# A change to a kernel

A Trainium2 kernel in Tile for eight cores. Each change is traced through the code before it is run; then its result is given, and at the end why.

## The inputs

From the reference program:

~~~python
kernel_name = 'mk_seq_postln_d1_jaxref_r8_7f1e28'
_drawn_inputs = setup_float32
def setup_float32(seed: int=0):
    np.random.seed(seed)
    _w = jnp.asarray
    def _L0_attn_setup():
        import jax, jax.numpy as jnp
        import numpy as np
        HIDDEN = 256
        N_HEADS = 16
        HEAD_DIM = HIDDEN // N_HEADS
        def rotate_half(x):
            x1, x2 = jnp.split(x, 2, axis=-1)
            return jnp.concatenate([-x2, x1], axis=-1)
        key = jax.random.key(0)
        k0, k1, k2, k3, k4 = jax.random.split(key, 5)
        B, S = (1, 256)
        scale = 1.0 / np.sqrt(HIDDEN)
        return {'hidden_states': jax.random.normal(k0, (B, S, HIDDEN), dtype=jnp.float32), 'Wq': jax.random.normal(k1, (HIDDEN, HIDDEN), dtype=jnp.float32) * scale, 'Wk': jax.random.normal(k2, (HIDDEN, HIDDEN), dtype=jnp.float32) * scale, 'Wv': jax.random.normal(k3, (HIDDEN, HIDDEN), dtype=jnp.float32) * scale, 'Wo': jax.random.normal(k4, (HIDDEN, HIDDEN), dtype=jnp.float32) * scale, 'gate': jnp.zeros((1, N_HEADS, 1, 1), dtype=jnp.float32)}
    _L0_attn_in = _L0_attn_setup()
    def _L0_ffn_setup():
        import jax, jax.numpy as jnp
        import numpy as np
        B, S, H = (2, 128, 256)
        E, K, F = (8, 2, 176)
        N_SHARED = 2
        FS = F * N_SHARED
        ROUTED_SCALE = 1.0
        def _swiglu_mlp(x, wg, wu, wd):
            return jax.nn.silu(x @ wg.T) * (x @ wu.T) @ wd.T
        key = jax.random.key(0)
        ks = jax.random.split(key, 8)
        def w(k, shape, fan_in):
            return jax.random.normal(k, shape, jnp.float32) * (1.0 / np.sqrt(fan_in))
        return {'hidden_states': jax.random.normal(ks[0], (B, S, H), jnp.float32), 'gate_weight': w(ks[1], (E, H), H), 'w_gate': w(ks[2], (E, F, H), H), 'w_up': w(ks[3], (E, F, H), H), 'w_down': w(ks[4], (E, H, F), F), 'sw_gate': w(ks[5], (FS, H), H), 'sw_up': w(ks[6], (FS, H), H), 'sw_down': w(ks[7], (H, FS), FS)}
    _L0_ffn_in = _L0_ffn_setup()
    _d = {'L0_attn_hidden_states': _L0_attn_in['hidden_states'], 'L0_attn_Wq': _L0_attn_in['Wq'], 'L0_attn_Wk': _L0_attn_in['Wk'], 'L0_attn_Wv': _L0_attn_in['Wv'], 'L0_attn_Wo': _L0_attn_in['Wo'], 'L0_attn_gate': _L0_attn_in['gate'], 'L0_ffn_gate_weight': _L0_ffn_in['gate_weight'], 'L0_ffn_w_gate': _L0_ffn_in['w_gate'], 'L0_ffn_w_up': _L0_ffn_in['w_up'], 'L0_ffn_w_down': _L0_ffn_in['w_down'], 'L0_ffn_sw_gate': _L0_ffn_in['sw_gate'], 'L0_ffn_sw_up': _L0_ffn_in['sw_up'], 'L0_ffn_sw_down': _L0_ffn_in['sw_down']}
    _x0 = _d['L0_attn_hidden_states']
    _d['L0_attn_hidden_states'] = jax.random.normal(jax.random.fold_in(jax.random.key(0), 1), (4, 512, 256), dtype=_x0.dtype)
    del _x0
    return _d
def setup_float32(seed=0):
    import zlib
    import numpy as np
    out = dict(_drawn_inputs(seed))
    spreads = {'L0_attn_gate': (0.0, 0.742)}
    factors = {}
    for name, (base, spread) in spreads.items():
        noise = np.random.default_rng([zlib.crc32(name.encode()), seed]).standard_normal(out[name].shape)
        drawn = base * np.exp(spread * noise) if base else spread * noise
        out[name] = jnp.asarray(drawn.astype(out[name].dtype))
    for name, factor in factors.items():
        out[name] = (out[name] * factor).astype(out[name].dtype)
    return out
def setup_inputs():
    return {k: jnp.asarray(v).astype(jnp.bfloat16) for k, v in setup_float32(0).items()}
~~~

## The kernel

This version passes the check below.

~~~python
import numpy as np
import ml_dtypes
from concourse import bass, mybir
from concourse.libnrt import PhysicalAddress
from concourse.replica_groups import get_dma_mask_from_physical, logical_to_physical_core_id
BF = mybir.dt.bfloat16
F32 = mybir.dt.float32
AF = mybir.ActivationFunctionType
OP = mybir.AluOpType
ET = mybir.EngineType
NH, HD, H = 16, 16, 256
E, F, FS = 8, 176, 352
NT = 14
LIM = 70.0
def input_shard_spec():
    return {"L0_attn_hidden_states": (("core_a", "core_b"), None, None)}
def _bf(a):
    return np.ascontiguousarray(np.asarray(a, np.float32).astype(ml_dtypes.bfloat16))
def _constants():
    inv = 1.0 / 10000.0 ** (np.arange(0, H, 2, dtype=np.float32) / np.float32(H))
    fr = np.arange(512, dtype=np.float32)[None, :] * inv[:, None]
    cos, sin = np.cos(fr), np.sin(fr)
    rope = np.stack([cos, sin], 1)
    rope = np.concatenate([rope, rope[:, :, :256]], 2)
    sel = np.zeros((16, 11, 128), np.float32)
    for j in range(11):
        for p in range(128):
            sel[(128 * j + p) // F, j, p] = 1.0
    return _bf(rope), _bf(sel.reshape(16, -1))
def kernel(tc, ins, outs):
    nc = tc.nc
    x = ins["L0_attn_hidden_states"]
    out = outs[0]
    rope_np, sel_np = _constants()
    rope_d = nc.inline_tensor(rope_np, name="rope_tab")
    sel_d = nc.inline_tensor(sel_np, name="sel_tab")
    PE, ACT, DVE = ET.PE, ET.Activation, ET.DVE
    U32 = mybir.dt.uint32
    with (
        tc.sbuf_pool(name="sb", bufs=1) as sb,
        tc.sbuf_pool(name="wk", bufs=2) as wk,
        tc.psum_pool(name="ps", bufs=2) as ps,
    ):
        def big(name, shape, dt=F32):
            return ps.tile(shape, dt, name=name, tag="s", bufs=2)
        def side_bank(name, shape, dt=F32):
            return ps.tile(shape, dt, name=name, tag="c", bufs=2)
        def acc_bank(name, shape, dt=F32):
            return ps.tile(shape, dt, name=name, tag="pv", bufs=1)
        def y_bank(name, shape, dt=F32):
            return ps.tile(shape, dt, name=name, tag="y", bufs=1)
        T = {}
        for name, shape in (
            ("xT", [128, 2, 512]), ("xo", [128, 2, H]), ("rope", [128, 2, 512]), ("ident", [128, 128]),
            ("hmask", [128, 8, 128]), ("warm", [128, 256]), ("hm", [128, 8]), ("gt", [128, NH]), ("gwn", [8, H]),
            ("sel", [128, 11 * 128]), ("swdn", [128, 2, 384]), ("wdn", [128, 2, E, F]),
            ("va", [128, 4, NH, HD + 2]), ("cwp", [128, 2, 128]),
            ("wTg", [128, 2, E * F]), ("wTu", [128, 2, E * F]), ("wTsg", [128, 2, 384]), ("wTsu", [128, 2, 384]),
            ("nWq", [128, 2, H]), ("nWk", [128, 2, H]), ("nWv", [128, 2, H]), ("nWo", [128, 2, H]),
            ("tWq", [128, 2, H]), ("tWk", [128, 2, H]), ("tWv", [128, 2, H]),
            ("q_r", [128, 2, 256]), ("k_r", [128, 2, 512]), ("kf", [128, 2, 512]), ("qf", [128, 2, 256]),
            ("mblk", [128, 2, 144]), ("woT", [128, 2, H]), ("gwT", [128, 2, 8]), ("wdT", [128, NT, H]),
            ("kft", [128, 4, 2, 128]), ("t1", [128, 2, NH, HD]), ("x1", [128, 2, H]), ("yo", [128, 2, H]),
            ("x1T", [128, 2, 2, 128]), ("cwT", [128, 2, 128]), ("recv", [128, 2, 8, H]),
        ):
            T[name] = sb.tile(shape, BF, name=name)
        xT, xo, rope, ident, hmask, warm, hm = (T[k] for k in ("xT", "xo", "rope", "ident", "hmask", "warm", "hm"))
        q_r, k_r, va, kf, qf, mblk = (T[k] for k in ("q_r", "k_r", "va", "kf", "qf", "mblk"))
        woT, gwT, wdT, t1, x1, yo, x1T, cwT, recv, sel, cwp = (
            T[k] for k in ("woT", "gwT", "wdT", "t1", "x1", "yo", "x1T", "cwT", "recv", "sel", "cwp")
        )
        scr = sb.tile([128, 1], F32, name="scr")
        cst = sb.tile([128, 8], F32, name="cst")
        gg = sb.tile([128, 2, NH], F32, name="gg")
        ggr = sb.tile([128, NH], F32, name="ggr")
        def halves(a):
            return a.rearrange("(q p) c -> p q c", p=128)
        wd_flat = T["wdn"][:].rearrange("p c e f -> p c (e f)")
        pvs = {}
        V = {}
        qh = {}
        raws = {}
        def start():
            nc.vector.memset(warm[:].bitcast(U32), 0)
            nc.vector.memset(hm[:], 1.0)
            nc.vector.memset(ident[:], 1.0)
            nc.scalar.dma_start(out=T["nWq"][:], in_=halves(ins["L0_attn_Wq"]))
            nc.scalar.dma_start(out=T["nWk"][:], in_=halves(ins["L0_attn_Wk"]))
            nc.scalar.activation(scr[:], warm[:, 0:1], AF.Exp)
            nc.gpsimd.affine_select(
                out=ident[:], in_=ident[:], pattern=[[-1, 128]], base=0, channel_multiplier=1,
                compare_op=OP.is_equal, fill=0.0,
            )
            nc.gpsimd.affine_select(
                out=hm[:], in_=hm[:], pattern=[[-HD, 8]], base=0, channel_multiplier=1, compare_op=OP.is_ge, fill=0.0
            )
            nc.gpsimd.affine_select(
                out=hm[:], in_=hm[:], pattern=[[HD, 8]], base=HD - 1, channel_multiplier=-1, compare_op=OP.is_ge, fill=0.0
            )
            for arm in tc.SwitchCoreId([ET.SP], n=128):
                o = (arm.logical % 2) * 256
                nc.sync.dma_start_transpose(out=xT[:, :, 0:256], in_=x[0, o : o + 256, :])
                nc.sync.dma_start(out=rope[:], in_=rope_d[:, :, o : o + 512])
                nc.sync.dma_start_transpose(out=xT[:, :, 256:512], in_=x[0, 256 - o : 512 - o, :])
                nc.sync.dma_start(out=xo[:], in_=halves(x[0, o : o + 256, :]))
            nc.gpsimd.dma_start(out=T["nWv"][:], in_=halves(ins["L0_attn_Wv"]))
            nc.gpsimd.dma_start(
                out=T["gt"][:], in_=ins["L0_attn_gate"].rearrange("a h b c -> (a b c) h").to_broadcast([128, NH])
            )
            nc.gpsimd.dma_start(out=T["gwn"][:], in_=ins["L0_ffn_gate_weight"][:, :])
            nc.gpsimd.dma_start(out=T["nWo"][:], in_=halves(ins["L0_attn_Wo"]))
            nc.vector.memset(sel[:].bitcast(U32), 0)
            nc.vector.memset(T["swdn"][:, :, FS:], 0.0)
            for k in ("wTsg", "wTsu"):
                nc.vector.memset(T[k][:, :, FS:], 0.0)
            nc.vector.memset(va[:, :, :, HD + 1 : HD + 2], 1.0)
            nc.vector.memset(cst[:, 0:1], -0.5)
            nc.vector.memset(cst[:, 1:2], 1e-5)
            nc.vector.memset(cwp[:], 0.0)
            nc.vector.tensor_copy(hmask[:], hm[:].unsqueeze(2).to_broadcast([128, 8, 128]))
            nc.gpsimd.dma_start(out=sel[0:16, :], in_=sel_d[:, :])
            nc.gpsimd.dma_start(out=T["swdn"][:, :, 0:FS], in_=halves(ins["L0_ffn_sw_down"]))
            for hc in range(2):
                nc.sync.dma_start(
                    out=T["wdn"][:, hc],
                    in_=ins["L0_ffn_w_down"][:, hc * 128 : (hc + 1) * 128, :].rearrange("e p f -> p e f"),
                )
            nc.sync.dma_start_transpose(out=T["wTg"][:], in_=ins["L0_ffn_w_gate"].rearrange("e f h -> (e f) h"))
            nc.sync.dma_start_transpose(out=T["wTu"][:], in_=ins["L0_ffn_w_up"].rearrange("e f h -> (e f) h"))
            nc.sync.dma_start_transpose(out=T["wTsg"][:, :, 0:FS], in_=ins["L0_ffn_sw_gate"][:, :])
            nc.sync.dma_start_transpose(out=T["wTsu"][:, :, 0:FS], in_=ins["L0_ffn_sw_up"][:, :])
            for hc in range(2):
                nc.sync.dma_start_transpose(out=wdT[:, 0:11, hc * 128 : (hc + 1) * 128], in_=wd_flat[:, hc, :])
                nc.sync.dma_start_transpose(out=wdT[:, 11:14, hc * 128 : (hc + 1) * 128], in_=T["swdn"][:, hc, :])
            pwm = y_bank("pwm", [128, 256])
            for _ in range(10):
                nc.tensor.matmul(pwm[:], lhsT=warm[:, 0:128], rhs=warm[:], start=True, stop=True)
        def wtrans(k, eng, alloc):
            p = alloc("pw", [128, 2, H], BF)
            for oc in range(2):
                for hc in range(2):
                    nc.tensor.transpose(
                        p[:, hc, oc * 128 : (oc + 1) * 128], T["n" + k][:, oc, hc * 128 : (hc + 1) * 128], ident[:]
                    )
            eng(T["t" + k][:], p[:])
        def proj(wname, tok0, alloc):
            p = alloc("pq", [128, 2, 256])
            for dc in range(2):
                for hc in range(2):
                    nc.tensor.matmul(
                        p[:, dc, :], lhsT=T["t" + wname][:, hc, dc * 128 : (dc + 1) * 128],
                        rhs=xT[:, hc, tok0 : tok0 + 256], start=(hc == 0), stop=(hc == 1),
                    )
            raw = sb.tile([128, 2, 256], BF, name="raw%s%d" % (wname, tok0))
            nc.scalar.copy(raw[:], p[:])
            raws[wname, tok0] = raw
        def rot(wname, tok0, dst, dst0, dc):
            raw = raws[wname, tok0]
            a = wk.tile([128, 256], BF, name="ra")
            b = wk.tile([128, 256], BF, name="rb")
            nc.vector.tensor_tensor(out=a[:], in0=raw[:, dc, :], in1=rope[:, 0, tok0 : tok0 + 256], op=OP.mult)
            nc.vector.tensor_tensor(out=b[:], in0=raw[:, 1 - dc, :], in1=rope[:, 1, tok0 : tok0 + 256], op=OP.mult)
            nc.vector.tensor_tensor(
                out=dst[:, dc, dst0 : dst0 + 256], in0=a[:], in1=b[:], op=OP.add if dc else OP.subtract
            )
        def mask_q(qt, dc, h0=0, h1=8):
            if (qt, dc) not in qh:
                qh[qt, dc] = sb.tile([128, 8, 128], BF, name="qh%d%d" % (qt, dc))
            nc.vector.tensor_tensor(
                out=qh[qt, dc][:, h0:h1, :],
                in0=q_r[:, dc, qt * 128 : (qt + 1) * 128].unsqueeze(1).to_broadcast([128, h1 - h0, 128]),
                in1=hmask[:, h0:h1, :], op=OP.mult,
            )
        def values(t2, alloc):
            p = alloc("pv_", [128, 2, H])
            for i in range(2):
                tt = t2 * 2 + i
                for hc in range(2):
                    nc.tensor.matmul(
                        p[:, i, :], lhsT=xT[:, hc, tt * 128 : (tt + 1) * 128], rhs=T["tWv"][:, hc, :],
                        start=(hc == 0), stop=(hc == 1),
                    )
            nc.scalar.copy(va[:, t2 * 2 : t2 * 2 + 2, :, 0:HD], p[:].rearrange("p t (h d) -> p t h d", h=NH))
        sc, ex_ = {}, {}
        def scores(u):
            qt, j = divmod(u, 8)
            dc, h0 = j // 4, 2 * (j % 4)
            s = big("s", [128, 4, 2, 128])
            for kt in range(4):
                nc.tensor.matmul(
                    s[:, kt], lhsT=k_r[:, dc, kt * 128 : (kt + 1) * 128], rhs=qh[qt, dc][:, h0 : h0 + 2, :],
                    start=True, stop=True,
                )
            sc[u] = s
        def exps(u):
            e = wk.tile([128, 4, 2, 128], BF, name="e", bufs=4)
            nc.scalar.activation(e[:], sc.pop(u)[:], AF.Exp, scale=0.25)
            ex_[u] = e
        def pv_unit(u):
            qt, j = divmod(u, 8)
            e = ex_.pop(u)
            if qt not in pvs:
                pvs[qt] = (y_bank if qt else acc_bank)("pv%d" % qt, [128, NH, HD + 1])
            for hh in range(2):
                h = 2 * j + hh
                for kt in range(4):
                    nc.tensor.matmul(
                        pvs[qt][:, h, :], lhsT=e[:, kt, hh, :], rhs=va[:, kt, h, 0 : HD + 1], start=(kt == 0), stop=(kt == 3)
                    )
        def check_sq():
            V["sq"] = {}
            for src, n in ((q_r, 256), (k_r, 512)):
                V["sq"][n] = sb.tile([128, 2, n], BF, name="sq%d" % n)
                nc.gpsimd.tensor_tensor(out=V["sq"][n][:], in0=src[:], in1=src[:], op=OP.mult)
        def check_norm():
            pn = side_bank("pn", [128, 6, 2, 8])
            for n, t0, nt in ((256, 0, 2), (512, 2, 4)):
                for t in range(nt):
                    for dc in range(2):
                        nc.tensor.matmul(
                            pn[:, t0 + t, dc, :], lhsT=V["sq"][n][:, dc, t * 128 : (t + 1) * 128], rhs=hm[:],
                            start=True, stop=True,
                        )
            V["nmax"] = sb.tile([128, 2], BF, name="nmax")
            for i, a in enumerate((pn[:, 0:2], pn[:, 2:6])):
                nc.vector.tensor_reduce(
                    V["nmax"][:, i : i + 1], a.rearrange("p t c h -> p (t c h)"), axis=mybir.AxisListType.X, op=OP.max
                )
        def check_flag():
            pf = side_bank("pf", [1, 2, 128])
            for i in range(2):
                nc.tensor.matmul(pf[:, i, :], lhsT=V["nmax"][:, i : i + 1], rhs=ident[:], start=True, stop=True)
            top = sb.tile([1, 2], F32, name="ntop")
            flag = sb.tile([1, 1], mybir.dt.int32, name="flag")
            nc.vector.tensor_reduce(top[:], pf[:], axis=mybir.AxisListType.X, op=OP.max)
            nc.vector.tensor_scalar(
                out=flag[:], in0=top[:, 0:1], scalar1=top[:, 1:2], scalar2=16.0 * LIM * LIM, op0=OP.mult, op1=OP.is_gt
            )
            V["flag"] = flag
        def exact_softmax(qt):
            if "reg" not in V:
                V["reg"] = nc.values_load(V["flag"][:], engines=(PE, ACT, DVE), min_val=0, max_val=1)
            with tc.If(V["reg"] != 0):
                mx = wk.tile([128, NH], BF, name="fmx")
                for h in range(NH):
                    s = side_bank("fs", [128, 512])
                    nc.tensor.matmul(
                        s[:], lhsT=qh[qt, h // 8][:, h % 8, :], rhs=k_r[:, h // 8, :], start=True, stop=True
                    )
                    nc.vector.tensor_reduce(mx[:, h : h + 1], s[:], axis=mybir.AxisListType.X, op=OP.max)
                pm = side_bank("fpm", [NH, 128], BF)
                nc.tensor.transpose(pm[:], mx[:], ident[:])
                neg = wk.tile([NH, 128], BF, name="fneg")
                nc.vector.memset(neg[:], -1.0)
                mb = wk.tile([NH, NH, 128], BF, name="fmb")
                nc.vector.tensor_tensor(
                    out=mb[:], in0=pm[:].unsqueeze(1).to_broadcast([NH, NH, 128]),
                    in1=ident[0:NH, 0:NH].unsqueeze(2).to_broadcast([NH, NH, 128]), op=OP.mult,
                )
                for h0 in range(0, NH, 4):
                    dc, hh = h0 // 8, h0 % 8
                    po = side_bank("fpo", [4 * (HD + 2), 512])
                    for kt in range(4):
                        s = side_bank("fs", [128, 512])
                        nc.tensor.matmul(
                            s[:], lhsT=k_r[:, dc, kt * 128 : (kt + 1) * 128], rhs=qh[qt, dc][:, hh : hh + 4, :],
                            start=True, stop=False,
                        )
                        nc.tensor.matmul(s[:], lhsT=neg[:], rhs=mb[:, h0 : h0 + 4, :], start=False, stop=True)
                        e = wk.tile([128, 512], BF, name="fe")
                        nc.scalar.activation(e[:], s[:], AF.Exp, scale=0.25)
                        nc.tensor.matmul(
                            po[:], lhsT=va[:, kt, h0 : h0 + 4, :].rearrange("p h e -> p (h e)"), rhs=e[:],
                            start=(kt == 0), stop=(kt == 3),
                        )
                    oT = wk.tile([4 * (HD + 2), 4, 128], BF, name="foT")
                    nc.vector.tensor_copy(oT[:].rearrange("p h t -> p (h t)"), po[:])
                    pt = side_bank("fpt", [128, 4, 90], BF)
                    ptf = pt[:].rearrange("p h e -> p (h e)")
                    for h in range(4):
                        nc.tensor.transpose(ptf[:, h * 72 : (h + 1) * 72], oT[:, h, :], ident[0:72, 0:72])
                    ra = wk.tile([128, 4], F32, name="fra")
                    nc.vector.reciprocal(ra[:], pt[:, :, HD])
                    nc.vector.tensor_tensor(
                        out=V["t2", qt][:, h0 : h0 + 4, :], in0=pt[:, :, 0:HD],
                        in1=ra[:].unsqueeze(2).to_broadcast([128, 4, HD]), op=OP.mult,
                    )
        fx = {}
        def feats_exp(n):
            fx[n] = sb.tile([128, 2, n], BF, name="fx%d" % n)
            nc.scalar.activation(fx[n][:], (k_r if n == 512 else q_r)[:], AF.Exp)
        def feats_relu():
            for src, n in ((k_r, 512), (q_r, 256)):
                fx["r", n] = sb.tile([128, 2, n], BF, name="rl%d" % n)
                nc.vector.tensor_scalar(out=fx["r", n][:], in0=src[:], scalar1=0.0, scalar2=None, op0=OP.max)
        def feats(n):
            nc.vector.tensor_scalar(out=fx[n][:], in0=fx[n][:], scalar1=1.0, scalar2=None, op0=OP.min)
            nc.vector.tensor_tensor(out=(kf if n == 512 else qf)[:], in0=fx[n][:], in1=fx["r", n][:], op=OP.add)
        def memory_t(t0):
            pt = side_bank("pkf", [128, 2, 2, 128], BF)
            for i in range(2):
                for dc in range(2):
                    nc.tensor.transpose(pt[:, i, dc, :], kf[:, dc, (t0 + i) * 128 : (t0 + i + 1) * 128], ident[:])
            nc.vector.tensor_copy(T["kft"][:, t0 : t0 + 2], pt[:])
        def memory():
            pm = side_bank("pm", [128, 2, 144])
            for dc in range(2):
                for tt in range(4):
                    nc.tensor.matmul(
                        pm[:, dc, :], lhsT=T["kft"][:, tt, dc, :],
                        rhs=va[:, tt, dc * 8 : dc * 8 + 8, :].rearrange("p h e -> p (h e)"),
                        start=(tt == 0), stop=(tt == 3),
                    )
            nc.vector.tensor_tensor(
                out=mblk[:].rearrange("p c (h e) -> p c h e", h=8),
                in0=pm[:].rearrange("p c (h e) -> p c h e", h=8),
                in1=hmask[:, :, 0 : HD + 2].unsqueeze(1).to_broadcast([128, 2, 8, HD + 2]), op=OP.mult,
            )
        def gates_exp():
            nc.scalar.activation(gg[:, 0, :], T["gt"][:], AF.Exp, scale=-1.0)
            nc.scalar.activation(gg[:, 1, :], T["gt"][:], AF.Exp, scale=1.0)
        def gates():
            nc.vector.tensor_scalar(
                out=va[:, :, :, HD], in0=gg[:, 1, :].unsqueeze(1).to_broadcast([128, 4, NH]), scalar1=1.0, scalar2=None,
                op0=OP.add,
            )
            nc.vector.tensor_scalar(out=gg[:, 0, :], in0=gg[:, 0, :], scalar1=1.0, scalar2=None, op0=OP.add)
            nc.vector.reciprocal(ggr[:], gg[:, 0, :])
        def prep_wo():
            p = side_bank("pwo", [128, 2, H + 8], BF)
            for oc in range(2):
                for hc in range(2):
                    nc.tensor.transpose(
                        p[:, hc, oc * 128 : (oc + 1) * 128], T["nWo"][:, oc, hc * 128 : (hc + 1) * 128], ident[:]
                    )
            for hc in range(2):
                nc.tensor.transpose(p[:, hc, H : H + 8], T["gwn"][:, hc * 128 : (hc + 1) * 128], ident[0:8, 0:8])
            nc.vector.tensor_copy(woT[:], p[:, :, 0:H])
            nc.vector.tensor_copy(gwT[:], p[:, :, H : H + 8])
        def lin(qt):
            pm = side_bank("pmo", [128, NH, HD + 2])
            for dc in range(2):
                nc.tensor.matmul(
                    pm[:, dc * 8 : dc * 8 + 8, :].rearrange("p h e -> p (h e)"),
                    lhsT=qf[:, dc, qt * 128 : (qt + 1) * 128], rhs=mblk[:, dc, :], start=True, stop=True,
                )
            ra = wk.tile([128, NH], F32, name="ra0")
            nc.vector.reciprocal(ra[:], pm[:, :, HD + 1])
            nc.vector.tensor_tensor(out=ra[:], in0=ra[:], in1=ggr[:], op=OP.mult)
            nc.vector.tensor_tensor(
                out=t1[:, qt], in0=pm[:, :, 0:HD], in1=ra[:].unsqueeze(2).to_broadcast([128, NH, HD]), op=OP.mult
            )
        def attn_a(qt, h0=0, h1=NH):
            pv = pvs[qt]
            if ("t2", qt) not in V:
                V["t2", qt] = wk.tile([128, NH, HD], BF, name="t2")
            ra = wk.tile([128, NH], F32, name="ra1", bufs=3)
            nc.vector.reciprocal(ra[:, h0:h1], pv[:, h0:h1, HD])
            nc.vector.tensor_tensor(
                out=V["t2", qt][:, h0:h1, :], in0=pv[:, h0:h1, 0:HD],
                in1=ra[:, h0:h1].unsqueeze(2).to_broadcast([128, h1 - h0, HD]), op=OP.mult,
            )
        def attn_s(qt):
            V["pct", qt] = acc_bank("pct", [128, 2, 128])
            for dc in range(2):
                nc.tensor.matmul(
                    V["pct", qt][:, dc, :], lhsT=t1[:, qt, dc * 8 : dc * 8 + 8, :], rhs=ident[:],
                    start=(dc == 0), stop=False,
                )
        def attn_b(qt):
            cT = wk.tile([128, 2, 128], BF, name="cT")
            for dc in range(2):
                nc.tensor.matmul(
                    V["pct", qt][:, dc, :], lhsT=V["t2", qt][:, dc * 8 : dc * 8 + 8, :], rhs=ident[:],
                    start=False, stop=(dc == 1),
                )
            nc.vector.tensor_copy(cT[:], V["pct", qt][:])
            V["cT", qt] = cT
        def ln_a(key, r):
            st = wk.tile([128, 6], F32, name="st")
            mv = wk.tile([128, 2], F32, name="mv")
            nc.vector.bn_stats(st[:], r)
            nc.vector.bn_aggr(mv[:], st[:])
            rs = wk.tile([128, 1], F32, name="rs")
            nc.gpsimd.tensor_tensor(out=rs[:], in0=mv[:, 1:2], in1=cst[:, 1:2], op=OP.add)
            nc.gpsimd.tensor_tensor(out=rs[:], in0=rs[:], in1=cst[:, 0:1], op=OP.pow)
            V[key] = (r, mv, rs)
        def ln_b(key, dst):
            r, mv, rs = V[key]
            nc.vector.tensor_scalar(out=dst, in0=r, scalar1=mv[:, 0:1], scalar2=rs[:], op0=OP.subtract, op1=OP.mult)
        def attn_c(qt):
            po = side_bank("po", [128, H])
            nc.tensor.matmul(po[:], lhsT=ident[:], rhs=xo[:, qt, :], start=True, stop=False)
            for dc in range(2):
                nc.tensor.matmul(po[:], lhsT=V["cT", qt][:, dc, :], rhs=woT[:, dc, :], start=False, stop=(dc == 1))
            ln_a(("l1", qt), po[:])
        def attn_d(qt):
            ln_b(("l1", qt), x1[:, qt, :])
        def router_a(qt):
            pt = side_bank("pxt", [128, 2, 128], BF)
            for hc in range(2):
                nc.tensor.transpose(pt[:, hc, :], x1[:, qt, hc * 128 : (hc + 1) * 128], ident[:])
            nc.vector.tensor_copy(x1T[:, qt], pt[:])
        def router_b(qt):
            pr = side_bank("pr", [128, 8])
            for hc in range(2):
                nc.tensor.matmul(pr[:], lhsT=x1T[:, qt, hc, :], rhs=gwT[:, hc, :], start=(hc == 0), stop=(hc == 1))
            t = {k: wk.tile([128, n], F32, name="rt_" + k) for k, n in
                 (("top", 8), ("th", 8), ("dn", 8), ("ex", 8), ("sel2", 8), ("zs", 1), ("nm", 1), ("den", 1))}
            t["lg"] = pr
            nc.vector.max(out=t["top"][:], in_=pr[:])
            nc.vector.tensor_scalar(out=t["nm"][:], in0=t["top"][:, 0:1], scalar1=-0.5, scalar2=None, op0=OP.mult)
            V["rt", qt] = t
        def router_exp(qt):
            t = V["rt", qt]
            nc.scalar.activation(t["th"][:], t["lg"][:], AF.Tanh, bias=t["nm"][:], scale=0.5)
        def router_w(qt):
            t = V["rt", qt]
            nc.vector.tensor_scalar(out=t["dn"][:], in0=t["th"][:], scalar1=-1.0, scalar2=1.0, op0=OP.mult, op1=OP.add)
            nc.vector.reciprocal(t["dn"][:], t["dn"][:])
            nc.vector.scalar_tensor_tensor(
                out=t["ex"][:], in0=t["th"][:], scalar=1.0, in1=t["dn"][:], op0=OP.add, op1=OP.mult,
                accum_out=t["zs"][:],
            )
            nc.vector.scalar_tensor_tensor(
                out=t["sel2"][:], in0=t["lg"][:], scalar=t["top"][:, 1:2], in1=t["ex"][:], op0=OP.is_ge, op1=OP.mult,
                accum_out=t["den"][:],
            )
            den = t["den"]
            nc.vector.scalar_tensor_tensor(out=den[:], in0=t["zs"][:], scalar=1e-20, in1=den[:], op0=OP.mult, op1=OP.add)
            nc.vector.reciprocal(den[:], den[:])
            nc.vector.tensor_scalar(out=cwp[:, qt, 0:8], in0=t["sel2"][:], scalar1=den[:], scalar2=None, op0=OP.mult)
        def router_t(qt):
            pc = side_bank("pcw", [128, 128], BF)
            nc.tensor.transpose(pc[:], cwp[:, qt, :], ident[:])
            nc.vector.tensor_copy(cwT[:, qt], pc[:])
        m = {}
        def units(u0):
            return min(4, NT - u0)
        def gate_up(qt, u0, part=None):
            n = units(u0)
            if ("p", qt, u0) not in m:
                m["p", qt, u0] = big("pgu", [128, 2, 4, 128])
            p = m["p", qt, u0]
            for ki, k in enumerate(("g", "u")):
                if part is not None and ki != part:
                    continue
                for i in range(n):
                    j = u0 + i
                    for hc in range(2):
                        lw = (
                            T["wT" + k][:, hc, j * 128 : (j + 1) * 128] if j < 11
                            else T["wTs" + k][:, hc, (j - 11) * 128 : (j - 10) * 128]
                        )
                        nc.tensor.matmul(p[:, ki, i, :], lhsT=lw, rhs=x1T[:, qt, hc, :], start=(hc == 0), stop=(hc == 1))
        def act_unit(qt, u0):
            n, p = units(u0), m["p", qt, u0]
            a = wk.tile([128, 4, 128], BF, name="ma", bufs=3)
            nc.scalar.activation(a[:, 0:n], p[:, 0, 0:n], AF.Silu)
            u = wk.tile([128, 4, 128], BF, name="mu", bufs=3)
            nc.scalar.copy(u[:, 0:n], p[:, 1, 0:n])
            m["au", qt, u0] = (a, u)
        def glu(qt, u0, eng=nc.vector):
            n, (a, u) = units(u0), m["au", qt, u0]
            b = wk.tile([128, 4, 128], BF, name="mb", bufs=4)
            eng.tensor_tensor(out=b[:, 0:n], in0=a[:, 0:n], in1=u[:, 0:n], op=OP.mult)
            m["b", qt, u0] = b
        def weight_b(qt, u0):
            pb = acc_bank("pb", [128, 4, 128])
            for i in range(min(4, 11 - u0)):
                nc.tensor.matmul(
                    pb[:, i, :], lhsT=sel[:, (u0 + i) * 128 : (u0 + i + 1) * 128], rhs=cwT[:, qt], start=True, stop=True
                )
            m["pb", qt, u0] = pb
        def weigh(qt, u0):
            n = min(4, 11 - u0)
            hT = wk.tile([128, 4, 128], BF, name="mh", bufs=3)
            nc.vector.tensor_tensor(
                out=hT[:, 0:n], in0=m["b", qt, u0][:, 0:n], in1=m["pb", qt, u0][:, 0:n], op=OP.mult
            )
            m["h", qt, u0] = hT
        def down(qt, u0, last=False):
            if ("py", qt) not in V:
                V["py", qt] = (side_bank if qt else y_bank)("py", [128, H])[:]
            py = V["py", qt]
            if u0 == 12:
                nc.tensor.matmul(py, lhsT=ident[:], rhs=x1[:, qt, :], start=True, stop=False)
            for i in range(units(u0)):
                j = u0 + i
                src = m["h" if j < 11 else "b", qt, u0]
                nc.tensor.matmul(py, lhsT=src[:, i, :], rhs=wdT[:, j, :], start=False, stop=(last and i == units(u0) - 1))
        with tc.manual_schedule(engines={ACT}):
            with tc.manual_schedule(engines={PE, DVE}):
                start()
                wtrans("Wq", nc.scalar.copy, big)
                wtrans("Wk", nc.vector.tensor_copy, big)
                proj("Wq", 0, side_bank)
                proj("Wk", 0, side_bank)
                wtrans("Wv", nc.scalar.copy, acc_bank)
                proj("Wk", 256, big)
                rot("Wq", 0, q_r, 0, 0)
                mask_q(0, 0, 0, 4)
                rot("Wk", 0, k_r, 0, 0)
                rot("Wk", 256, k_r, 256, 0)
                values(0, side_bank)
                values(1, side_bank)
                scores(0)
                gates_exp()
                gates()
                mask_q(0, 0, 4, 8)
                rot("Wq", 0, q_r, 0, 1)
                rot("Wk", 0, k_r, 0, 1)
                rot("Wk", 256, k_r, 256, 1)
                mask_q(0, 1)
                side = {
                    1: lambda: (prep_wo(), check_sq(), feats_relu()),
                    2: lambda: (feats_exp(512), feats(512)),
                    3: lambda: (check_norm(), memory_t(0)),
                    4: lambda: (memory_t(2), feats_exp(256), check_flag()),
                    5: lambda: (feats(256), mask_q(1, 0), memory()),
                    6: lambda: lin(0),
                    7: lambda: lin(1),
                    8: lambda: (attn_a(0), exact_softmax(0)),
                    9: lambda: (attn_s(0), attn_b(0), mask_q(1, 1)),
                    10: lambda: attn_c(0),
                    11: lambda: attn_d(0),
                    12: lambda: router_a(0),
                    13: lambda: (router_b(0), router_exp(0)),
                    14: lambda: gate_up(0, 12),
                    15: lambda: (attn_a(1, 0, 14), router_w(0)),
                }
                for g in range(16):
                    exps(g)
                    if g == 8:
                        pv_unit(7)
                    if g + 1 < 16:
                        scores(g + 1)
                    if g and g != 8:
                        pv_unit(g - 1)
                    if g in side:
                        side[g]()
                    if g == 8:
                        nc.vector.tensor_copy(recv[0:1, 0, 0, 0:1], mblk[0:1, 0, 0:1])
                attn_s(1)
                pv_unit(15)
                attn_a(1, 14, 16)
                exact_softmax(1)
                gate_up(0, 0)
                attn_b(1)
                router_t(0)
                act_unit(0, 12)
                glu(0, 12, nc.gpsimd)
                act_unit(0, 0)
                attn_c(1)
                gate_up(0, 4, 0)
                weight_b(0, 0)
                glu(0, 0)
                weigh(0, 0)
                gate_up(0, 4, 1)
                act_unit(0, 4)
                down(0, 12)
                attn_d(1)
                gate_up(0, 8)
                act_unit(0, 8)
                router_a(1)
                glu(0, 4)
                weight_b(0, 4)
                router_b(1)
                router_exp(1)
                weigh(0, 4)
                gate_up(1, 12)
                act_unit(1, 12)
                glu(1, 12, nc.gpsimd)
                down(0, 0)
                weight_b(0, 8)
                gate_up(1, 0)
                act_unit(1, 0)
                router_w(1)
                glu(0, 8)
                weigh(0, 8)
                down(0, 4)
                router_t(1)
                gate_up(1, 4)
                act_unit(1, 4)
                glu(1, 0)
                down(0, 8, True)
                weight_b(1, 0)
                weigh(1, 0)
                down(1, 12)
                gate_up(1, 8)
                act_unit(1, 8)
                glu(1, 4)
                weight_b(1, 4)
                weigh(1, 4)
                down(1, 0)
                ln_a(("l2", 0), V["py", 0])
                weight_b(1, 8)
                glu(1, 8)
                weigh(1, 8)
                down(1, 4)
                ln_b(("l2", 0), yo[:, 0, :])
                down(1, 8, True)
            outr = out[:, :, :].flatten_outer_dims().rearrange("(r q p) c -> q p r c", r=8, q=2)
            with tc.collective(replica_groups=[list(range(8))], shared_outs=[recv[:]], sems=2) as cc:
                for qt in range(2):
                    if qt == 1:
                        ln_a(("l2", 1), V["py", 1])
                        ln_b(("l2", 1), yo[:, 1, :])
                    nc.scalar.dma_start(out=outr[qt, :, 0, :], in_=yo[:, qt, :])
                    for arm in tc.SwitchCoreId([ET.Pool, ET.SP], n=256):
                        node = arm.pa.node_id
                        rank = arm.logical % 8
                        first = arm.logical - rank
                        phys = [logical_to_physical_core_id(first + r, node, trn_type="TRN2") for r in range(8)]
                        if rank:
                            pa = PhysicalAddress.from_phys(phys[0])
                            cc.remote_dma(
                                recv[:, qt, rank, :], yo[:, qt, :], remote_sem=cc.sems[qt], pid=pa.pnc, routing_id=pa.rid,
                                dma_engine_mask=get_dma_mask_from_physical(phys[rank], phys[0]),
                            )
                        else:
                            if qt == 0:
                                cc.wait_entry_barrier(synchronizes=[recv[:]])
                            n = sum(get_dma_mask_from_physical(p, phys[0]).bit_count() for p in phys[1:])
                            cc.wait_inc(cc.sems[qt], n, acquire=[recv[:, qt]])
                            nc.sync.dma_start(out=outr[qt, :, 1:8, :], in_=recv[:, qt, 1:8, :])
~~~

## The check

Each version is built for the chip and then run in the instruction-level simulator with its race detector on. The run must end, and the outputs must be finite and agree with the reference within bounds. A version can fail by a data race, a semaphore race, a deadlock, NaN or inf, wrong values, a read of memory that it has not written, or a refusal by the build. The simulator fills memory that was never written with NaN and refuses most reads of bytes that still belong to an earlier tile. Tile gives a tile its slot at its first write; tiles of one tag take their slots in the order in which the code first writes them, while other ready work may be reordered; a deadlock over slots is found when the kernel is built.

## Change 1, to the kernel above

~~~diff
--- before.py
+++ after.py
@@ -163,10 +163,10 @@
             nc.vector.tensor_tensor(
                 out=dst[:, dc, dst0 : dst0 + 256], in0=a[:], in1=b[:], op=OP.add if dc else OP.subtract
             )
-        def mask_q(qt, dc, h0=0, h1=8):
+        def mask_q(qt, dc, h0=0, h1=8, eng=nc.vector):
             if (qt, dc) not in qh:
                 qh[qt, dc] = sb.tile([128, 8, 128], BF, name="qh%d%d" % (qt, dc))
-            nc.vector.tensor_tensor(
+            eng.tensor_tensor(
                 out=qh[qt, dc][:, h0:h1, :],
                 in0=q_r[:, dc, qt * 128 : (qt + 1) * 128].unsqueeze(1).to_broadcast([128, h1 - h0, 128]),
                 in1=hmask[:, h0:h1, :], op=OP.mult,
@@ -289,10 +289,11 @@
         def feats_exp(n):
             fx[n] = sb.tile([128, 2, n], BF, name="fx%d" % n)
             nc.scalar.activation(fx[n][:], (k_r if n == 512 else q_r)[:], AF.Exp)
-        def feats_relu():
-            for src, n in ((k_r, 512), (q_r, 256)):
-                fx["r", n] = sb.tile([128, 2, n], BF, name="rl%d" % n)
-                nc.vector.tensor_scalar(out=fx["r", n][:], in0=src[:], scalar1=0.0, scalar2=None, op0=OP.max)
+        def feats_relu(n):
+            fx["r", n] = sb.tile([128, 2, n], BF, name="rl%d" % n)
+            nc.vector.tensor_scalar(
+                out=fx["r", n][:], in0=(k_r if n == 512 else q_r)[:], scalar1=0.0, scalar2=None, op0=OP.max
+            )
         def feats(n):
             nc.vector.tensor_scalar(out=fx[n][:], in0=fx[n][:], scalar1=1.0, scalar2=None, op0=OP.min)
             nc.vector.tensor_tensor(out=(kf if n == 512 else qf)[:], in0=fx[n][:], in1=fx["r", n][:], op=OP.add)
@@ -335,8 +336,10 @@
                     )
             for hc in range(2):
                 nc.tensor.transpose(p[:, hc, H : H + 8], T["gwn"][:, hc * 128 : (hc + 1) * 128], ident[0:8, 0:8])
-            nc.vector.tensor_copy(woT[:], p[:, :, 0:H])
-            nc.vector.tensor_copy(gwT[:], p[:, :, H : H + 8])
+            V["pwo"] = p
+        def copy_wo():
+            nc.vector.tensor_copy(woT[:], V["pwo"][:, :, 0:H])
+            nc.vector.tensor_copy(gwT[:], V["pwo"][:, :, H : H + 8])
         def lin(qt):
             pm = side_bank("pmo", [128, NH, HD + 2])
             for dc in range(2):
@@ -407,7 +410,9 @@
                 nc.tensor.matmul(pr[:], lhsT=x1T[:, qt, hc, :], rhs=gwT[:, hc, :], start=(hc == 0), stop=(hc == 1))
             t = {k: wk.tile([128, n], F32, name="rt_" + k) for k, n in
                  (("top", 8), ("th", 8), ("dn", 8), ("ex", 8), ("sel2", 8), ("zs", 1), ("nm", 1), ("den", 1))}
-            t["lg"] = pr
+            t["lg"] = pr if qt else wk.tile([128, 8], F32, name="rt_lg")
+            if qt == 0:
+                nc.vector.tensor_copy(t["lg"][:], pr[:])
             nc.vector.max(out=t["top"][:], in_=pr[:])
             nc.vector.tensor_scalar(out=t["nm"][:], in0=t["top"][:, 0:1], scalar1=-0.5, scalar2=None, op0=OP.mult)
             V["rt", qt] = t
@@ -422,12 +427,17 @@
                 out=t["ex"][:], in0=t["th"][:], scalar=1.0, in1=t["dn"][:], op0=OP.add, op1=OP.mult,
                 accum_out=t["zs"][:],
             )
+        def router_v(qt):
+            t = V["rt", qt]
             nc.vector.scalar_tensor_tensor(
                 out=t["sel2"][:], in0=t["lg"][:], scalar=t["top"][:, 1:2], in1=t["ex"][:], op0=OP.is_ge, op1=OP.mult,
                 accum_out=t["den"][:],
             )
             den = t["den"]
             nc.vector.scalar_tensor_tensor(out=den[:], in0=t["zs"][:], scalar=1e-20, in1=den[:], op0=OP.mult, op1=OP.add)
+        def router_u(qt):
+            t = V["rt", qt]
+            den = t["den"]
             nc.vector.reciprocal(den[:], den[:])
             nc.vector.tensor_scalar(out=cwp[:, qt, 0:8], in0=t["sel2"][:], scalar1=den[:], scalar2=None, op0=OP.mult)
         def router_t(qt):
@@ -513,21 +523,21 @@
                 rot("Wk", 256, k_r, 256, 1)
                 mask_q(0, 1)
                 side = {
-                    1: lambda: (prep_wo(), check_sq(), feats_relu()),
-                    2: lambda: (feats_exp(512), feats(512)),
-                    3: lambda: (check_norm(), memory_t(0)),
-                    4: lambda: (memory_t(2), feats_exp(256), check_flag()),
-                    5: lambda: (feats(256), mask_q(1, 0), memory()),
-                    6: lambda: lin(0),
-                    7: lambda: lin(1),
+                    1: lambda: (prep_wo(), check_sq()),
+                    2: lambda: (feats_relu(512), feats_exp(512), feats(512), copy_wo()),
+                    3: lambda: (mask_q(1, 0, eng=nc.gpsimd), mask_q(1, 1, eng=nc.gpsimd), feats_relu(256)),
+                    4: lambda: (memory_t(0), check_norm(), feats_exp(256)),
+                    5: lambda: (memory_t(2), check_flag(), feats(256)),
+                    6: memory,
+                    7: lambda: lin(0),
                     8: lambda: (attn_a(0), exact_softmax(0)),
-                    9: lambda: (attn_s(0), attn_b(0), mask_q(1, 1)),
-                    10: lambda: attn_c(0),
+                    9: lambda: (attn_s(0), attn_b(0)),
+                    10: lambda: (attn_c(0), lin(1)),
                     11: lambda: attn_d(0),
                     12: lambda: router_a(0),
-                    13: lambda: (router_b(0), router_exp(0)),
-                    14: lambda: gate_up(0, 12),
-                    15: lambda: (attn_a(1, 0, 14), router_w(0)),
+                    13: lambda: router_b(0),
+                    14: lambda: router_exp(0),
+                    15: lambda: (attn_a(1, 0, 14), gate_up(0, 12), router_w(0)),
                 }
                 for g in range(16):
                     exps(g)
@@ -546,13 +556,15 @@
                 attn_a(1, 14, 16)
                 exact_softmax(1)
                 gate_up(0, 0)
+                router_v(0)
                 attn_b(1)
-                router_t(0)
+                router_u(0)
                 act_unit(0, 12)
                 glu(0, 12, nc.gpsimd)
                 act_unit(0, 0)
+                gate_up(0, 4, 0)
                 attn_c(1)
-                gate_up(0, 4, 0)
+                router_t(0)
                 weight_b(0, 0)
                 glu(0, 0)
                 weigh(0, 0)
@@ -562,38 +574,40 @@
                 attn_d(1)
                 gate_up(0, 8)
                 act_unit(0, 8)
+                weight_b(0, 4)
                 router_a(1)
                 glu(0, 4)
-                weight_b(0, 4)
                 router_b(1)
                 router_exp(1)
                 weigh(0, 4)
                 gate_up(1, 12)
                 act_unit(1, 12)
                 glu(1, 12, nc.gpsimd)
-                down(0, 0)
                 weight_b(0, 8)
                 gate_up(1, 0)
                 act_unit(1, 0)
+                down(0, 0)
                 router_w(1)
+                router_v(1)
                 glu(0, 8)
+                router_u(1)
                 weigh(0, 8)
                 down(0, 4)
-                router_t(1)
                 gate_up(1, 4)
                 act_unit(1, 4)
+                router_t(1)
                 glu(1, 0)
                 down(0, 8, True)
+                gate_up(1, 8)
+                act_unit(1, 8)
                 weight_b(1, 0)
                 weigh(1, 0)
                 down(1, 12)
-                gate_up(1, 8)
-                act_unit(1, 8)
                 glu(1, 4)
                 weight_b(1, 4)
+                ln_a(("l2", 0), V["py", 0])
                 weigh(1, 4)
                 down(1, 0)
-                ln_a(("l2", 0), V["py", 0])
                 weight_b(1, 8)
                 glu(1, 8)
                 weigh(1, 8)
~~~

### Trace

1. The hunks in order.
 - `mask_q` gains `eng`; it touches `qh`, `q_r`, `hmask` in SBUF.
 - `feats_relu` becomes per `n`.
 - `prep_wo` keeps its tile in `V["pwo"]`, and `copy_wo` evacuates it (tag "c").
 - `router_b` copies the logits into `rt_lg` for `qt == 0`.
 - `router_w` is split into `router_w`, `router_v`, `router_u`.
 - The `side` table is rearranged.
 - The tail is reordered: `gate_up`, `weight_b`, `down`, `router_t`, `ln_a` move (tags "c", "pv", "s", "ma", "mb", "mh").

2. `mask_q(1, 0, eng=nc.gpsimd)` at trip 3. Is the operand set legal there? `in0` is `q_r` with a zero step over 8 heads, `in1` is `hmask[:, 0:8, :]`, and the output is `qh[1, dc]`, all bf16 in SBUF from partition 0. The Trainium skill's PSUM page bars GpSimd from PSUM, and no operand is there. Both halves of `q_r` are written by `rot("Wq", ..., 0)` and `rot("Wq", ..., 1)` before the loop. The first readers are `scores(8)`, issued in trip 7, and `scores(12)`, issued in trip 11. Both tiles are created in trip 3, so `qh[qt, dc]` exists, and the data dependence is on the same tile. `exact_softmax(0)` reads only `qh[0, *]`. This place holds.

3. The feature chain, by trips.
 - Trip 2 runs `feats_relu(512)`, `feats_exp(512)`, `feats(512)`: `fx["r", 512]` and `fx[512]` both exist before `feats`.
 - Trip 3 runs `feats_relu(256)`, trip 4 `feats_exp(256)`, trip 5 `feats(256)`.
 - `memory_t(0)` in trip 4 and `memory_t(2)` in trip 5 read `kf` from trip 2 and fill `kft` 0..1 and 2..3.
 - `memory` in trip 6 reads all four; it is a bare function and `side[g]()` calls it with no argument.
 - `lin(0)` in trip 7 reads `qf` and `mblk`, both complete. `lin(1)` in trip 10 does too.
 - `recv[0:1, 0, 0, 0:1]` in trip 8 copies from `mblk`, written in trip 6.
 Each consumer follows its producer.

4. The safety check. `check_sq` is in trip 1, `check_norm` in trip 4, `check_flag` in trip 5. `V["sq"]`, `V["nmax"]` and `V["flag"]` are thus set in that order, and `values_load` comes in trip 8. Nothing reads the flag early.

5. Tag "c", two slots: can the held tiles form a cycle? In the loop the first part is `pwo`, `pkf`(0), `pn`, `pkf`(2), `pf`, `pm`, `pmo`(0). `pwo` is now held until `copy_wo` in trip 2. DVE reaches that after `feats(512)`, which needs ACT's `feats_exp(512)`, behind `exps(2)`. `exps(2)` needs `scores(2)`, which PE issues in trip 1 ahead of `prep_wo`. No edge returns to a later "c" tile. `pkf`(0) comes only in trip 4. Each later tile is evacuated by DVE in the same order.

6. Tag "c", middle. `po`(0) is written in trip 10 and stays held, because `ln_a` stores `r = po[:]` and `ln_b` reads it in `attn_d(0)`, trip 11. `pmo`(1) takes the other slot, and `lin(1)` empties it on DVE before `attn_d(0)`. `pxt`(0) in trip 12 and `pr`(0) in trip 13 follow. For `qt == 0` the readers of `pr` are `tensor_copy` and `max`, both in trip 13, so it is free before `exact_softmax(1)`, which needs two slots (`fpo` plus `fs`). `exact_softmax(0)` in trip 8 finds `pmo`(0) already read.

7. Tag "c", tail: `po`(1), `pcw`(0), `pxt`(1), `pr`(1), `pcw`(1), `py`(1). `po`(1) is held to `attn_d(1)`. `pcw`(0) takes the other slot, and `router_t(0)` copies it before `attn_d(1)` on DVE. `pxt`(1) comes after `attn_d(1)`. `pr`(1) is held until `router_v(1)`, while `pxt`(1) is already copied, so `pcw`(1) has that slot. `py`(1) starts in `down(1, 12)`, after `router_v(1)` has freed `pr`(1). No ring appears.

8. Tag "pv", one slot: `pct`(1), then `pb` for (0,0), (0,4), (0,8), (1,0), (1,4), (1,8). `pb`(0,0) waits for the `cT` copy in `attn_b(1)`, earlier on DVE. `weight_b(0, 4)` now precedes `router_a(1)`; it waits for `weigh(0, 0)`, which DVE runs before `attn_d(1)`. `weight_b(0, 8)` waits for `weigh(0, 4)`, which depends on `glu(0, 4)` and on `pb`(0,4), both earlier. `weight_b(1, 0)` waits for `weigh(0, 8)`, and `down(0, 8, True)` ahead of it on PE needs the same one. All point backwards.

9. Tag "s", two slots of two banks. `gate_up(0, 12)` in trip 15 takes the slot of unit 14, freed by `exps(14)`; `gate_up(0, 0)` takes that of unit 15. `gate_up(0, 4, 0)`, now ahead of `attn_c(1)`, needs `act_unit(0, 12)`, which ACT runs before anything that depends on `attn_c(1)`. `gate_up(1, 8)` needs `act_unit(1, 0)`, earlier on ACT.

10. SBUF rings.
 - "ma"/"mu", three slots: `act_unit(1, 0)` is the sixth and needs `glu(0, 4)`; `act_unit(1, 4)` can take the slot that `glu(0, 8)` frees; `act_unit(1, 8)` can take the one that `glu(1, 12)` frees. Each comes earlier. `glu(0, 8)` sits behind `router_w(1)`, which needs `router_exp(1)`, ahead of `act_unit(1, 12)` on ACT.
 - "mb", four slots: the eighth, `glu(1, 8)`, can take the slot that `weigh(1, 0)` frees, earlier on DVE.
 - "mh", three slots: `weigh(1, 0)` needs `down(0, 0)`, `weigh(1, 4)` needs `down(0, 4)`, `weigh(1, 8)` needs `down(0, 8)`; all earlier.

11. The router split. `router_w` leaves `ex` and `zs`, `router_v` leaves `sel2` and `den`, `router_u` writes `cwp[:, qt, 0:8]`, and `router_t` transposes it. The order for `qt` 0 and for 1 is w, v, u, t. `rt_lg` is fp32 and written before `router_exp(0)` and `router_v(0)` read it. In `router_v(0)` both tensor inputs are in SBUF and start at partition 0, so the Trainium skill's VectorE hang condition, inputs in different quadrants, is not met. `rt_lg` adds 64 bytes per partition.

12. Accumulation. Does moving `ln_a(("l2", 0), ...)` read `py`(0) too soon? `down(0, 8, True)` with `stop` is before it, and the (0,12), (0,0), (0,4), (0,8) order is kept. `pct`(1) gets its one `start` in `attn_s(1)`. The Trainium skill's PSUM page says such a matmul clears bits over the whole bank; nothing else uses that bank until the `cT` copy. `attn_a(1, 0, 14)` needs heads 0..13, complete after `pv_unit(14)` in trip 15.

13. Weighing: no fault was met. The riskiest new access is the held `V["pwo"]` with the reordered "c" tiles, and `copy_wo()` in trip 2, ahead of `memory_t(0)`, closes it. The tail rings also all point backwards. The forecast is a pass.

Verdict before the run: it passes the check (chance of passing: 90 in 100).

### Result

The version passed the check.

## Why change 1 passed

A near version deadlocked:

~~~text
concourse.bass_interp.DeadlockException: Deadlock detected!
Tile fs_1404 (needed by I-1402, BassTileConditionalBlock from kernel.py::243) is waiting for a slot of tag 'c' of pool 'ps' (bufs=2); only 1 of that tag's slots is held (by pr_1333), but this control-flow block can't start until as many are free as its body uses.
If the tiles on a line above must be live at the same time, raise bufs= for their tag or give some of them another tag.
Core 0, ins I-1599, InstMatmult from kernel.py::463 deadlocked waiting for instruction I-1402, BassTileConditionalBlock from kernel.py::243 to start in instruction I-1599
[cut]
~~~

From that version to this one:

~~~diff
--- before.py
+++ after.py
@@ -411,5 +411,7 @@
             t = {k: wk.tile([128, n], F32, name="rt_" + k) for k, n in
                  (("top", 8), ("th", 8), ("dn", 8), ("ex", 8), ("sel2", 8), ("zs", 1), ("nm", 1), ("den", 1))}
-            t["lg"] = pr
+            t["lg"] = pr if qt else wk.tile([128, 8], F32, name="rt_lg")
+            if qt == 0:
+                nc.vector.tensor_copy(t["lg"][:], pr[:])
             nc.vector.max(out=t["top"][:], in_=pr[:])
             nc.vector.tensor_scalar(out=t["nm"][:], in0=t["top"][:, 0:1], scalar1=-0.5, scalar2=None, op0=OP.mult)
~~~

The riskiest place is tag "c" (two slots) at `exact_softmax(1)`. Its `tc.If` body uses more than two tiles of that tag (`fs`, `fpm`, `fpo`, `fpt`), so both slots must be free before the block starts. The message states this rule: the block "can't start until as many are free as its body uses". The change moves the `is_ge` step, which reads `t["lg"]`, out of `router_w(0)`, which runs in trip 15, into `router_v(0)`, which runs after `exact_softmax(1)`.

In the near version `t["lg"] = pr`, so `router_v(0)` is the last reader of the PSUM tile `pr`. With DVE in manual order, that read stands behind the block, and the block waits for the slot `pr` holds. The message says just this: `fs_1404` wants a "c" slot and one is held "by pr_1333". The matmul I-1599, likely of `gate_up(0, 0)`, waits for the block to start.

Here, for `qt == 0`, `nc.vector.tensor_copy(t["lg"][:], pr[:])` moves the logits to `rt_lg` in SBUF. The readers of `pr` are then that copy and `nc.vector.max`, both in trip 13, so both slots are free at the block. `router_b(1)` may keep `pr`, as no later control-flow block uses a "c" slot. In the earlier kernel the whole of `router_w(0)` ran before `exact_softmax(1)`.

The trace in hindsight. Step 6 decided it: it names both readers of `pr`(0) in trip 13 and says it is "free before `exact_softmax(1)`, which needs two slots"; the near version's message confirms this point. Step 13 is false in its ranking: "The riskiest new access is the held `V["pwo"]`". The riskiest is the logits tile: `router_v(0)` reads `t["lg"]` after the conditional block, and the `rt_lg` copy closes it, not `copy_wo()`. The counts of tiles and slots in the other steps are right: eight `pgu` tiles over two slots, the sixth to eighth activation units over three, the eighth "mb" tile over four. The pass settles the doubts about the "c", "pv" and "s" orders in the build and simulator; a chip was not run.

To carry over. When a reader of a PSUM tile is moved past a conditional block under manual engine order, check that the tile's last read still precedes the block if the block's body needs every slot of that tag.
